# A change to a kernel

A Trainium2 kernel in raw Bass. Each change is traced through the code before it is run; then its result is given, and at the end why.

## The inputs

From the reference program:

~~~python
kernel_name = 'mk_flamingo_gated_d1_seqx_r2_9a6f6f'
~~~

The reference program's inputs, by name, type and shape:

~~~text
x: float32 [4, 1024, 1024]
ctx_1024: float32 [4, 1024, 512]
g_xattn: float32 [1]
g_ffn: float32 [1]
L0_xattn_in_proj_w: float32 [1024, 512]
L0_xattn_conv_w: float32 [1024, 1, 4]
L0_xattn_conv_b: float32 [1024]
L0_xattn_x_proj_w: float32 [64, 1024]
L0_xattn_dt_proj_w: float32 [1024, 32]
L0_xattn_dt_proj_b: float32 [1024]
L0_xattn_A_log: float32 [1024, 16]
L0_xattn_D: float32 [1024]
L0_ffn_router_w: float32 [1024, 16]
L0_ffn_router_b: float32 [16]
L0_ffn_expert_w: float32 [1024, 1024]
L0_ffn_expert_b: float32 [1024]
~~~

## The kernel

This version passes the check below. Parts that the changes do not touch are left out, as marked.

~~~python
from contextlib import ExitStack
import numpy as np
import concourse.bass as bass
from concourse import mybir
ALU = mybir.AluOpType
ACT = mybir.ActivationFunctionType
AX = mybir.AxisListType
F32 = mybir.dt.float32
U32 = mybir.dt.uint32
BF16 = mybir.dt.bfloat16
P = 128
B, L, D = 4, 1024, 1024
DM = 512
KC = DM // P
E = D // P
NS = 16
R = 32
TAPS = 4
HB = 2
T = L // HB
TT = T // P
NC = B * HB
NX = 16
TOPK = B * L // NX
EPS = 1e-5
GN = 2
GQ = NS // GN
G = E * GQ
QN = 2
QG = NS // QN
NQ = 4
QW = NS // NQ
NG = E * QG
NU = E * NS
NST = 8
NDB = 3
BITS = 30
HALO = TAPS - 1
IN_SLOT = [-79, -74] + [GQ * j - 85 for j in range(2, E)]
XIN_AT = CONV_AT = 3
IN_FIRST = [-63, -59, -54, -50, -46, -42, -37, -29]
HALO_SLOT, SILU_SLOT = [-24], [-22]
XP_SLOT, LOW_SLOT = [-20, -20, -19, -19], [-16]
DTP_SLOT = [GQ * e - 9 for e in range(E)]
SP_SLOT = [GQ * e - 7 for e in range(E)]
DTU_SLOT = [GQ * e - 5 for e in range(E)]
DCP_SLOT = [GQ * e - 2 for e in range(E)]
POOL_GROUPS = [g for g in range(NG) if g % QG in (1, 4, 7)]
DVE_GROUPS = [g for g in range(NG) if g not in POOL_GROUPS]
BM_SLOT = [g - 3 if g in POOL_GROUPS else max(g - 1, 0) for g in range(NG)]
NP = NG // 2
CM_SLOT = [2 * i + 2 for i in range(NP)]
SUM_SLOT = [g - g % 2 + 4 for g in range(NG)]
DIAG_SLOT = [GQ * e + 1 for e in range(E)]
SZ_SLOT = [5, 37]
SZT_SLOT = [GQ * e + 9 for e in range(5)] + [43, 48, 65]
SZC_SLOT = [s + 1 for s in SZT_SLOT]
Y_SLOT = [GQ * e + 11 for e in range(E)]
X2_SLOT = [s + 1 for s in Y_SLOT]
LN2_SLOT = [82 + 16 * t for t in range(TT)]
SQ_SLOT = [s + 1 for s in LN2_SLOT]
RS_SLOT = [s + 2 for s in LN2_SLOT]
XF_SLOT = [s + 5 for s in LN2_SLOT]
XFP_SLOT = [91 + 8 * f for f in range(2 * TT)]
XFT_SLOT = [s + 3 for s in XFP_SLOT]
LG_SLOT = [106 + 16 * t for t in range(TT)]
LGA_SLOT = [s + 2 for s in LG_SLOT]
SMI_SLOT, EXP_SLOT, SMO_SLOT, ST_SLOT = [LG_SLOT[-1] + 4], [LG_SLOT[-1] + 6], [LG_SLOT[-1] + 8], [LG_SLOT[-1] + 10]
UNIT_SLOT = [104 + 8 * i for i in range(2 * TT)]
STEP_SLOT = [s + k for s in UNIT_SLOT for k in (0, 1, 1, 2, 3, 3, 4, 5)]
UO_SLOT = [s + 7 for s in UNIT_SLOT]
SLOTTED = 2
NRING, NPIECE = 5, 3
NSLOT, NEARLY = 15, 9
def at(slots, g, h):
    return [(i, h - s // G) for i, s in enumerate(slots) if s % G == g and 0 <= h - s // G < NC]
def at_in(late_by, h, g):
    tasks = [(j, k) for j, k in at([s + late_by for s in IN_SLOT], g, h) if k > 1]
    if h == 0:
        tasks += [(j, 1) for j, s in enumerate(IN_FIRST) if s + late_by == g - G]
    return tasks
def n(h, K, k):
    return min(h * K + k, NC * K)
def wait(eng, sem, value):
    if value > 0:
        eng.wait_ge(sem, value)
def n_made(groups, h, g):
    return n(h, len(groups), sum(k <= g for k in groups))
def bank_of(h, k):
    return (h * NU + k) % NDB
def mamba_moe(nc, x, ctxT, g_xattn, g_ffn, winT, conv_w, conv_b, xpT, dtpT, dt_b, a_log, dvec,
              router_w, router_b, expert_w, expert_b, consts, row_masks, out):
    with ExitStack() as ctx:
        def sb(name, shape, dt=F32):
            return ctx.enter_context(nc.sbuf_tensor(name, shape, dt))
        def bank(name):
            return ctx.enter_context(nc.psum_tensor(name, [P, 512], F32))
        def sem(name):
            return ctx.enter_context(nc.semaphore(name))
        bc_dram = nc.dram_tensor("bc_scratch", [NC + 1, 2 * NS, T], F32, kind="Internal").ap()
        x2_dram = nc.dram_tensor("x2_scratch", [NC, P, TT, D], F32, kind="Internal").ap()
        prod_dram = nc.dram_tensor("product_scratch", [NC, P, TT, D], F32, kind="Internal").ap()
        win = [sb(f"win{i}", [P, KC, P]) for i in range(2)]
        xp = sb("xp", [P, E, 2 * R])
        dtp = [sb(f"dtp{i}", [R, P]) for i in range(2)]
        cw = sb("cw", [P, E, TAPS])
        cb = sb("cb", [P, E])
        dtb = sb("dtb", [P, E])
        an = sb("an", [P, E * NS])
        dv = sb("dv", [P, E])
        rw = sb("rw", [P, E, NX])
        rb = sb("rb", [1, NX])
        one = sb("one", [1, P])
        gg = sb("gg", [P, 2])
        tg = sb("tg", [P, 2])
        con = sb("con", [P, P])
        ident = con[:]
        csc = sb("csc", [P, 3])
        dvt = sb("dvt", [P, E])
        ddiag = sb("ddiag", [P, P])
        mhalf = sb("mhalf", [P, 1])
        ctx_sb = sb("ctx_sb", [P, KC, T])
        xt = sb("xt", [P, TT, D // 2])
        sz = sb("sz", [P, E // 2, T])
        halo = sb("halo", [P, E, HALO])
        halw = [sb(f"halw{i}", [P, E, HALO - i]) for i in range(HALO)]
        u = [sb(f"u{i}", [P, E, T]) for i in range(2)]
        steps = sb("steps", [P, 2, T])
        dt = [steps[:, i, :] for i in range(2)]
        dtu = [sb(f"dtu{i}", [P, T]) for i in range(2)]
# ... lines 131 to 142 left out
        coef = szT[1][:, 0:TT * NC].rearrange("p (t c) -> p t c", t=TT)
        stats = [sb("stats0", [P, TT, 2, 6]), szT[0][:, 224:224 + 12 * TT].rearrange("p (t a s) -> p t a s", t=TT, a=2)]
        ln1 = sb("ln1", [P, B, 2, E])
        mv2 = sb("mv2", [P, TT, 2])
        ve2 = sb("ve2", [P, TT])
        rs2 = sb("rs2", [P, TT])
        nm2 = sb("nm2", [P, TT])
        nb2 = sb("nb2", [P, TT])
        sums = sb("sums", [P, 2, TT])
        unread = sb("unread", [P, D], BF16)
        lg = sb("lg", [P, TT, NX])
        mx = sb("mx", [P, TT])
        sm = sb("sm", [P, TT])
        rc = sb("rc", [P, TT])
        S_tok = sb("S_tok", [P, TT, NC, NX])
        small = sb("small", [P, 16])
        bits = sb("bits", [P, 4], U32)
        bbc = sb("bbc", [P, NS, T])
        cbc = sb("cbc", [P, NS, T])
        pairs += [sb(f"states{i}", [P, 2 * QN, T]) for i in range(2, NST // 2)]
        states = [t[:, QN * i:QN * (i + 1), :] for t in pairs for i in range(2)]
        pDec = [bank(f"pDec{i}") for i in range(NDB)]
        pU = bank("pU")
        pY = bank("pY")
        pA = bank("pA")
        pD = bank("pD")
        pM = bank("pM")
        pIn = [pY, pM, *pDec, pU, pD, pA]
        win_first = [win[0][:], win[1][:], *(xfT[:, i] for i in range(2)), *(t.rearrange("p (k t) -> p k t", k=KC) for t in (*dt, *(t[:] for t in dtu)))]
        s_w = sem("weights_in")
        s_wf = [sem(f"win_first{j}_in") for j in range(E)]
        s_uf = sem("u_first_ready")
        s_c = sem("constants_ready")
        s_ctx = sem("context_in")
        s_dtp = [sem("dtp0_in"), sem("dtp1_in")]
        s_win = [sem("win0_in"), sem("win1_in")]
        s_x = sem("x_in")
        s_bcw = sem("bc_written")
        s_bq = [sem(f"b{q}_in") for q in range(NQ)]
        s_cq = [sem(f"c{q}_in") for q in range(NQ)]
        s_x2w = sem("x2_written")
        s_xr = [sem("x2_back0"), sem("x2_back1")]
        s_in = sem("inproj_done")
        s_xp = sem("xproj_done")
        s_dtm = sem("dtproj_done")
        s_ns = sem("states_summed")
        s_szp = sem("gate_turned")
        s_szs = sem("turned_gate_on_chip")
        s_xfp = sem("xf_transposed")
        s_lgm = sem("logits_done")
        s_lga = sem("logits_on_chip")
        s_xin = sem("xin_ready")
        s_u = sem("u_ready")
        s_low = sem("xproj_on_chip")
        s_sp = sem("step_size_ready")
        s_dec = sem("decay_ready")
        s_xf = sem("xf_ready")
        s_xfT = sem("xfT_ready")
        s_sz = sem("gate_ready")
        s_ex = sem("router_exp")
        s_cv = sem("conv_taps")
        s_hw = sem("halo_products")
        s_hal = sem("halo_added")
        s_bmd = sem("input_ready_dve")
        s_bmp = sem("input_ready_pool")
        s_scan = sem("scan_done")
        s_carry = sem("carry_saved")
        s_y = sem("y_ready")
        s_diag = sem("diagonal_ready")
        s_skip = sem("skip_added")
        s_stage = [sem(f"stage{i}_in") for i in range(2 * E)]
        s_ln1 = sem("ln1_steps")
        s_ln1v = sem("ln1_variance")
        s_ln1b = sem("ln1_done")
        s_rs1 = sem("ln1_rstd")
        s_zx = sem("gate_in")
        s_bn = sem("ln2_steps")
        s_rs2 = sem("ln2_rstd")
        s_sq = sem("ln2_squares")
        s_pr = sem("ln2_pow")
        s_sm = sem("softmax_steps")
        s_sto = sem("scores_ready")
        s_dt = sem("dt_ready")
        s_dcp = sem("dtu_in_psum")
        s_hc = sem("states_times_c")
        s_x2 = sem("x2_ready")
        s_srt = sem("scores_turned")
        s_b = sem("search_step")
        s_cnt = sem("counts_summed")
        s_sel = sem("selection_step")
        s_sp2 = sem("selection_sums")
        s_mask = sem("masks_in")
        s_big = sem("expert_bias_in")
        s_wk = [sem(f"expert_ring{i}_in") for i in range(NRING)]
        s_wres = sem("expert_weights_in")
        s_moe = sem("product_steps")
        s_pe = sem("product_on_chip")
        s_pw = sem("product_written")
        s_ld = [sem(f"tile{i}_back") for i in range(NSLOT)]
        s_o1 = sem("product_biased")
        s_o = sem("tile_done")
        s_st = [sem(f"out{i}_written") for i in range(NSLOT + 1)]
        block = ctx.enter_context(nc.Block())
        NW = 11
        EXP = "exp_and_others"
        def spread(t2):
            return t2[:].rearrange("p (a t) -> p a t", a=1).broadcast_to([P, QN, T])
        def tiles_of(t):
            return [t[:, 2 * i:2 * i + 2, :].rearrange("p s t -> p (s t)") for i in range(t.shape[1] // 2)]
        stage = [x for t in (bbc, *pairs, cbc, sz) for x in tiles_of(t)]
        stage += tiles_of(xt) + [xr[0][:], xr[1][:]] + tiles_of(wk)
        x_rows = x.rearrange("(b h) t d -> b (h t) d", h=HB)
        STAGED_B, STAGED_C = NS // 4, NS // 4 + NST // 2 + NS // 4
        STAGED_G = STAGED_C + E // 8
        def eT(e):
            return slice(e * P, (e + 1) * P)
        ebias = steps[:].rearrange("p a t -> p (a t)")
        masks = pairs[1][:, 3, :][:, 0:2 * P + NC]
        same_expert = masks[:, 0:P]
        earlier = masks[:, P:2 * P]
        seg_of = masks[:, 2 * P:2 * P + NC]
        x_last = [xt, ctx_sb]
        wres = bbc[:].rearrange("p s t -> p (s t)").rearrange("p (k d) -> p k d", k=E)
        product_last = tiles_of(wk) + [xr[0][:], xr[1][:]]
        p_last = [*pDec, pM]
        back = [x for t in (cbc, pairs[2], pairs[3], u[0], sz, bbc, u[1]) for x in tiles_of(t)]
        pr, x2b = back[0::2], back[1::2]
        srt, junk, gtm, eqm, cum, sele, ones = (pairs[i // 4][:, i % 4, :] for i in range(7))
        @block.sync
        def _(sp):
            def w(dst, src):
                sp.dma_start(dst, src).then_inc(s_w, 16)
            def load_ctx(h):
                wait(sp, s_in, n(h, E, 0))
                sp.dma_start(ctx_sb[:], ctxT[h]).then_inc(s_ctx, 16)
            def load_win(h, j):
                wait(sp, s_in, n(h, E, j - 1))
                sp.dma_start(win[j % 2][:], winT[j]).then_inc(s_win[j % 2], 16)
            def store_x2(h, part):
                if h < NC - 1:
                    wait(sp, s_x2, n(h, E, (part + 1) * (E // 2)))
                    sp.dma_start(x2_dram[h, :, :, part * 512:(part + 1) * 512], xt[:]).then_inc(s_x2w, 16)
            def load_dtp(h, e):
                wait(sp, s_dtm, n(h, E, e - 1))
                sp.dma_start(dtp[e % 2][:], dtpT[e]).then_inc(s_dtp[e % 2], 16)
            def load_gate(h, part):
                wait(sp, s_szp, n(h, E, part * (E // 2)))
                if h == 0 and part == 0:
                    sp.wait_ge(s_ln1, 2 * STAGED_G)
                src = x_rows[h // HB].rearrange("(e p) d -> p e d", p=P)[
                    :, part * (E // 2):(part + 1) * (E // 2), h % HB * T:(h % HB + 1) * T]
                sp.dma_start(sz[:], src).then_inc(s_zx, 16)
            def load_stage(i):
                for k in range(2 * i, 2 * i + 2):
                    sp.dma_start(stage[k], x_rows[k // E, (k % E) * P:(k % E + 1) * P, :]).then_inc(s_stage[i], 16)
            def load_x(h, part):
                if h == 0 and part == 0:
                    sp.wait_ge(s_ln1, 4 * E)
                if h == NC - 1 and part:
                    sp.wait_ge(s_in, n(NC, E, 0))
                else:
                    wait(sp, s_x2w, n(h, 32, 16 * part))
                sp.dma_start(x_last[part if h == NC - 1 else 0][:], x[h].rearrange("(t p) d -> p t d", p=P)[
                    :, :, part * 512:(part + 1) * 512]).then_inc(s_x, 16)
            def load_xr(h, t):
                if h == NC - 1:
                    return
                if t == 0:
                    wait(sp, s_x2w, n(h, 32, 32))
                else:
                    wait(sp, s_xfp, n(h, 2 * TT, 2 * (t - 1)))
                sp.dma_start(xr[t % 2][:], x2_dram[h, :, t, :]).then_inc(s_xr[t % 2], 16)
            def load_step(h, i):
                if h < NC - 1:
                    c = n(h, 2 * TT * E, i)
                    k = i % E
                    hh = i // E % 2
                    wait(sp, s_moe, c - NRING + 1)
                    sp.dma_start(wk[:, c % NRING, :], expert_w[k * P:(k + 1) * P, hh * 512:(hh + 1) * 512]) \
                        .then_inc(s_wk[c % NRING], 16)
            def store_unit(h, i):
                if h < NC - 1:
                    wait(sp, s_pe, n(h, 2 * TT, i + 1))
                    sp.dma_start(prod_dram[h, :, i // 2, i % 2 * 512:(i % 2 + 1) * 512], stg[:]).then_inc(s_pw, 16)
            def store_bc(h):
                wait(sp, s_low, n(h, 1, 1))
                sp.dma_start(bc_dram[h], xpr[R:2 * R, :]).then_inc(s_bcw, 16)
                wait(sp, s_bcw, n(h, 16, 16))
            def broadcast(dst, h, row):
                src = bc_dram[h, row:row + QW, :].rearrange("s t -> (s t)")
                src = src.rearrange("(a f) -> a f", a=1).broadcast_to([P, QW * T])
                return sp.dma_start(dst.rearrange("p s t -> p (s t)"), src)
            def load_b(h, q):
                wait(sp, s_scan, n(h - 1, NU, NS * (E - 1) + QW * q + QN + 1))
                broadcast(bbc[:, QW * q:QW * (q + 1), :], h, QW * q).then_inc(s_bq[q], 16)
            def load_c(h, q):
                wait(sp, s_hc, n(h, NP, q + 1 - NQ))
                broadcast(cbc[:, QW * q:QW * (q + 1), :], h, NS + QW * q).then_inc(s_cq[q], 16)
            WIN_SLOT = [IN_SLOT[j] - G + 1 for j in (E - 2, E - 1)] + [IN_SLOT[j] + 1 for j in range(E - 2)]
            WIN_FIRST = [None, None] + [IN_FIRST[j] + 1 + G for j in range(E - 2)]
            GATE_SLOT = [2, 34]
            STX_SLOT = [37, 5 + G]
            LX_SLOT = [7, 39]
            XR_SLOT = [12 + G, 21 + G] + [XFP_SLOT[1] + 1, XFP_SLOT[3] + 1]
            WK_SLOT = [s - 3 for s in STEP_SLOT]
            UW_SLOT = [s + 1 for s in UO_SLOT]
            CTX_SLOT = [IN_SLOT[-1] - G + 2]
            STB_SLOT = [LOW_SLOT[0] + 1]
            DTW_SLOT = [DTP_SLOT[e] - 15 for e in range(E)]
            LB_SLOT = [-6, -4, -2, 0]
            LC_SLOT = [-3, -1, 1, 3]
            def side(h, g):
                for i, k in at(WIN_SLOT, g, h):
                    if k > 1:
                        load_win(k, i)
                if h == 0 and g in WIN_FIRST:
                    load_win(1, WIN_FIRST.index(g))
                for i, k in at(DTW_SLOT, g, h):
                    load_dtp(k, i)
                for i, k in at(GATE_SLOT, g, h):
                    load_gate(k, i)
                for i, k in at(STX_SLOT, g, h):
                    store_x2(k, i)
                for i, k in at(LX_SLOT, g, h):
                    load_x(k, i)
                for i, k in at(XR_SLOT, g, h):
                    load_xr(k, i)
                for i, k in at(CTX_SLOT, g, h):
                    load_ctx(k)
                for i, k in at(WK_SLOT, g, h):
                    load_step(k, i)
                for i, k in at(UW_SLOT, g, h):
                    store_unit(k, i)
                for i, k in at(STB_SLOT, g, h):
                    store_bc(k)
                for i, k in at(LB_SLOT, g, h):
                    load_b(k, i)
                for i, k in at(LC_SLOT, g, h):
                    load_c(k, i)
            def half(h):
                for g in range(G):
                    side(h, g)
            load_ctx(0)
            sp.dma_start(win_first[0], winT[0]).then_inc(s_wf[0], 16)
            w(con[:], consts)
            for dst, src in ((cw, conv_w), (cb, conv_b), (dtb, dt_b), (dv, dvec), (xp, xpT), (al, a_log),
                             (rw, router_w)):
                w(dst if dst is al else dst[:], src)
            w(rb[:], router_b.rearrange("(a s) -> a s", a=1))
            w(gg[:, 0:1], g_xattn.rearrange("(a s) -> a s", a=1).broadcast_to([P, 1]))
            w(gg[:, 1:2], g_ffn.rearrange("(a s) -> a s", a=1).broadcast_to([P, 1]))
            for j in range(1, E):
                sp.dma_start(win_first[j], winT[j]).then_inc(s_wf[j], 16)
                load_stage(j - 1)
            load_dtp(0, 0)
            load_dtp(0, 1)
            for i in range(E - 1, 2 * E):
                load_stage(i)
            load_win(1, 0)
            load_win(1, 1)
            load_ctx(1)
            store_bc(0)
            sp.wait_ge(s_ln1, 2 * STAGED_B)
            for q in range(3):
                load_b(0, q)
            sp.wait_ge(s_ln1, 2 * STAGED_C)
            for q in range(2):
                load_c(0, q)
            load_dtp(0, 2)
            for h in range(NC):
                half(h)
            sp.wait_ge(s_bmd, n(NC, len(DVE_GROUPS), 0))
            sp.wait_ge(s_bmp, n(NC, len(POOL_GROUPS), 0))
            for k in range(E):
                sp.dma_start(wres[:, k, :], expert_w[k * P:(k + 1) * P, :]).then_inc(s_wres, 16)
            for h in range(NC, NC + 2):
                half(h)
            def load_back(i):
                h, t = divmod(i, TT)
                sp.wait_ge(s_pw, 16 * 2 * (i + 1))
                sp.dma_start(pr[i], prod_dram[h, :, t, :]).then_inc(s_ld[i], 16)
                sp.dma_start(x2b[i], x2_dram[h, :, t, :]).then_inc(s_ld[i], 16)
            sp.wait_ge(s_hc, n(NC, NP, 0))
            sp.wait_ge(s_ns, n(NC, NG, 0))
            sp.wait_ge(s_szp, n(NC, E, 0))
            sp.wait_ge(s_x2w, n(NC - 1, 32, 0))
            sp.dma_start(masks, row_masks).then_inc(s_mask, 16)
            sp.dma_start(ebias, expert_b.rearrange("(a f) -> a f", a=1).broadcast_to([P, D])).then_inc(s_big, 16)
            for i in range(NEARLY):
                load_back(i)
            sp.wait_ge(s_moe, n(NC, 2 * TT * E, 0))
            for i in range(NEARLY, NSLOT):
                load_back(i)
            for i in range(NC * TT):
                h, t = divmod(i, TT)
                sp.wait_ge(s_o, i + 1)
                slot = i % NSLOT if h < NC - 1 else NSLOT
                sp.dma_start(out[h, t * P:(t + 1) * P, :], product_last[t] if h == NC - 1 else pr[slot]).then_inc(s_st[slot], 16)
            for i in range(NSLOT):
                sp.wait_ge(s_st[i], 16 * len(range(i, NC * TT - TT, NSLOT)))
            sp.wait_ge(s_st[NSLOT], 16 * TT)
        @block.tensor
        def _(pe):
            def inproj(h, j, gates):
                wait(pe, s_szs, gates)
                if j == 0:
                    wait(pe, s_ctx, n(h, 16, 16))
                    wait(pe, s_low, n(h, 1, 0))
                else:
                    wait(pe, s_cv, n(h, HALO * E, HALO * j))
                wait(pe, s_win[j % 2], n(h - 1, 16 * E // 2, 16 * (j // 2 + 1)))
                for part in range(KC):
                    mm = pe.matmul(pA[:], win[j % 2][:, part, :], ctx_sb[:, part, :],
                                   start=(part == 0), stop=(part == KC - 1))
                mm.then_inc(s_in, 1)
            def xproj(h, part, gates):
                wait(pe, s_szs, gates)
                if part == 0:
                    wait(pe, s_u, n(h, 1, 0))
                for e in range(part * 2, part * 2 + 2):
                    mm = pe.matmul(pA[0:2 * R, :], xp[:, e, :], u[h % 2][:, e, :], start=(e == 0), stop=(e == E - 1))
                if part == 3:
                    mm.then_inc(s_xp, 1)
            def dtproj(h, e):
                wait(pe, s_low, n(h, 1, 1))
                wait(pe, s_dtp[e % 2], n(h, 16 * E // 2, 16 * (e // 2 + 1)))
                wait(pe, s_sp, n(h, E, e))
                pe.matmul(pD[:], dtp[e % 2][:], xpr[0:R, :], start=True, stop=True).then_inc(s_dtm, 1)
            def sum_states(h, g):
# ... lines 472 to 479 left out
                for i in range(QN):
                    for t in range(TT):
                        mm = pe.matmul(pY[:, eT(t)], states[g % NST][:, i, eT(t)], ident, start=False,
                                       stop=(q == QG - 1 and i == QN - 1 and t == TT - 1), is_transpose=True)
                mm.then_inc(s_ns, 1)
            def turn_gate(h, e, taps, lows):
                wait(pe, s_sz, n(h, E, e + 1))
                wait(pe, s_cv, taps)
                wait(pe, s_low, lows)
                wait(pe, s_szs, n(h, E, e))
                for t in range(TT):
                    mm = pe.transpose(pA[:, eT(t)], sz[:, e % (E // 2), eT(t)], ident)
                mm.then_inc(s_szp, 1)
            def turn_xf(h, f, steps_read, logits_before):
                t = f // 2
                last = h == NC - 1
                wait(pe, s_xf, n(h, TT, t + 1))
                wait(pe, s_sp, steps_read)
                wait(pe, s_lga, logits_before)
                wait(pe, s_xfT, n(h, 2 * TT, max(f - 1, 0) if last else f))
                if last and f == 1:
                    wait(pe, s_szs, n(NC, E, 0))
                for k in range(4):
                    mm = pe.transpose((pA if last and f % 2 else pD)[:, eT(k)], xr[t % 2][:, eT(4 * (f % 2) + k)], ident)
                mm.then_inc(s_xfp, 1)
            def piece_of(h, f):
                if h == NC - 1:
                    return u[1][:, f, :].rearrange("p (k t) -> p k t", k=4)
                return xfT[:, (h * 2 * TT + f) % NPIECE]
            def logits(h, t, steps_read):
                wait(pe, s_xfT, n(h, 2 * TT, 2 * t + 2))
                wait(pe, s_sp, steps_read)
                pe.matmul(pD[:, 0:NX], one[:], rb[:], start=True, stop=False)
                for f in range(2):
                    piece = piece_of(h, 2 * t + f)
                    for k in range(4):
                        mm = pe.matmul(pD[:, 0:NX], piece[:, k, :], rw[:, 4 * f + k, :],
                                       start=False, stop=(f == 1 and k == 3))
                mm.then_inc(s_lgm, 1)
            def product_step(h, i, bank=pM):
# ... lines 520 to 522 left out
                if k == 0:
                    wait(pe, s_pe, n(h, 2 * TT, unit) if bank is pM else 0)
                if k % 4 == 0:
                    wait(pe, s_xfT, n(h, 2 * TT, 2 * t + k // 4 + 1))
                if h == NC - 1:
                    pe.wait_ge(s_wres, 16 * E)
                    weights = wres[:, k, hh * 512:(hh + 1) * 512]
                else:
                    wait(pe, s_wk[c % NRING], 16 * (c // NRING + 1))
                    weights = wk[:, c % NRING, :]
                pe.matmul(bank[:], piece_of(h, 2 * t + k // 4)[:, k % 4, :], weights, start=(k == 0), stop=(k == E - 1)) \
                    .then_inc(s_moe, 1)
            def latest(slots, g):
                when, i, k = max(((s % G) if (s % G) <= g else (s % G) - G, i, s // G + (0 if (s % G) <= g else 1))
                                 for i, s in enumerate(slots))
                return i, k
            def side(h, g):
                e, ke = latest(SZT_SLOT, g)
                gates = n(h - ke, E, e + 1)
                for j, k in at_in(0, h, g):
                    inproj(k, j, gates)
                for i, k in at(XP_SLOT, g, h):
                    xproj(k, i, gates)
                for e, k in at(DTP_SLOT, g, h):
                    f, kf = latest(XFP_SLOT, g)
                    wait(pe, s_xfT, n(h - kf, 2 * TT, f + 1))
                    dtproj(k, e)
                late(h, g)
            def taps_before(h, g):
                if h == 0 and g < IN_SLOT[0] % G:
                    return HALO * (E + sum(s + G < g for s in IN_FIRST))
                j, k = latest(IN_SLOT, g)
                return n(h - k, HALO * E, HALO * (j + 1))
            def late(h, g):
                for i, k in at(SUM_SLOT, g, h):
                    sum_states(k, i)
                for e, k in at(SZT_SLOT, g, h):
                    turn_gate(k, e, taps_before(h, g), n(k, 1, 2 if SZT_SLOT[e] > XP_SLOT[0] + G else 1))
                e, ke = latest(SP_SLOT, g)
                steps_read = n(h - ke, E, e + 1)
# ... lines 563 to 567 left out
                for i, k in at(STEP_SLOT, g, h):
                    if k < NC - 1 or i < SLOTTED * 2 * E:
                        product_step(k, i)
            def half(h):
                for g in range(G):
                    side(h, g)
# ... lines 574 to 612 left out
        def _(act):
            def xin_ready(h, j, bank=pA):
                wait(act, s_in, n(h, E, j + 1))
                wait(act, s_skip, n(h - 2, E, j + 1))
                if h % HB == 0:
                    nc.scalar.copy(halo[:, j, :], bank[:, T - HALO:T])
                nc.scalar.activation(u[h % 2][:, j, :], bank[:], ACT.Identity, bias=cb[:, j:j + 1],
                                     scale=cw[:, j, HALO:HALO + 1]).then_inc(s_xin, 1)
            def silu_u(h):
                wait(act, s_cv, n(h, HALO * E, HALO * E))
                if h % HB:
                    wait(act, s_hal, (h // HB + 1) * HALO)
                uu = u[h % 2][:].rearrange("p e t -> p (e t)")
                nc.scalar.activation(uu, uu, ACT.Silu).then_inc(s_u, 1)
            def low(h, bank=pA):
                wait(act, s_xp, n(h, 1, 1))
                wait(act, s_dtm, n(h, E, 0))
                wait(act, s_bcw, n(h, 16, 0))
                nc.scalar.activation(xpr[:], bank[0:2 * R, :], ACT.Copy, scale=csc[0:2 * R, 2:3]).then_inc(s_low, 1)
            def softplus(h, e):
                wait(act, s_dtm, n(h, E, e + 1))
                wait(act, s_dt, n(h, E, e - 1))
                wait(act, s_dec, n(h, NU, NS * (e - 1)))
                nc.scalar.activation(dt[e % 2], pD[:], ACT.Softplus, bias=dtb[:, e:e + 1]).then_inc(s_sp, 1)
            def dtu_copy(h, e):
                wait(act, s_dt, n(h, E, e + 1))
                wait(act, s_bmd, n_made(DVE_GROUPS, h, QG * e - 1))
                nc.scalar.copy(pU[:], dtu[e % 2][:]).then_inc(s_dcp, 1)
            def keep_carry(h, g):
                e, q = divmod(g, QG)
                wait(act, s_scan, n(h, NU, QN * (g + 1)))
                nc.scalar.copy(carry[:, e, q * QN:(q + 1) * QN], states[g % NST][:, :, T - 1]).then_inc(s_carry, 1)
            def decays(h, g):
                e = g // GQ
                if g % GQ == 0:
                    wait(act, s_sp, n(h, E, e + 1))
                for i in range(GN):
                    k = g * GN + i
                    if k % QN == 1:
                        if k >= 2 * QN and h % HB == 0:
                            keep_carry(h, k // QN - 2)
                        elif k < 2 * QN and h % HB == 1:
                            keep_carry(h - 1, NG - 2 + k // QN)
                    wait(act, s_scan, n(h, NU, k - NDB + 1))
                    nc.scalar.activation(pDec[bank_of(h, k)][:], dt[e % 2], ACT.Exp, scale=an[:, k:k + 1]).then_inc(s_dec, 1)
            def diagonal(h, e):
                wait(act, s_skip, n(h, E, e))
                nc.scalar.activation(ddiag[:], ident, ACT.Copy, scale=dvt[:, e:e + 1]).then_inc(s_diag, 1)
            def gate_out(h, e):
                wait(act, s_szp, n(h, E, e + 1))
                wait(act, s_y, n(h, E, e - 1))
                if h == 0 and e == 1:
                    act.wait_ge(s_ln1b, 2)
                nc.scalar.copy(szT[(e + 1) % 2][:], pA[:]).then_inc(s_szs, 1)
            def row_mean(h, t):
                k = n(h, 3 * TT, 3 * t)
                wait(act, s_xr[t % 2], n(h, 16 * TT // 2, 16 * (t // 2 + 1)))
                nc.scalar.activation(unread[:], xr[t % 2][:], ACT.Copy, accum_out=sums[:, 0, t:t + 1]).then_inc(s_bn, 1)
                act.wait_ge(s_bn, k + 1)
                nc.scalar.activation(nm2[:, t:t + 1], sums[:, 0, t:t + 1], ACT.Copy, scale=-1.0 / D).then_inc(s_bn, 1)
            def row_variance(h, t):
                act.wait_ge(s_bn, n(h, 3 * TT, 3 * t) + 2)
                nc.scalar.activation(unread[:], xr[t % 2][:], ACT.Square, bias=nm2[:, t:t + 1],
                                     accum_out=sums[:, 1, t:t + 1]).then_inc(s_sq, 1)
                act.wait_ge(s_sq, n(h, TT, t + 1))
                nc.scalar.activation(ve2[:, t:t + 1], sums[:, 1, t:t + 1], ACT.Copy, scale=1.0 / D,
                                     bias=EPS).then_inc(s_bn, 1)
            def norm_x2(h, t):
                wait(act, s_rs2, n(h, TT, t + 1))
                bias, scale = nb2[:, t:t + 1], rs2[:, t:t + 1]
                if h == NC - 1:
                    act.wait_ge(s_xfp, n(h, 2 * TT, 2 * (t - 1)))
                    for part in range(2):
                        z = nc.scalar.activation(xr[t % 2][:, part * 512:(part + 1) * 512], x_last[part][:, t, :], ACT.Identity,
                                                 bias=bias, scale=scale)
                else:
                    z = nc.scalar.activation(xr[t % 2][:], xr[t % 2][:], ACT.Identity, bias=bias, scale=scale)
                z.then_inc(s_xf, 1)
            def xfT_out(h, f):
                wait(act, s_xfp, n(h, 2 * TT, f + 1))
                if h == NC - 1:
                    if f == 0:
                        act.wait_ge(s_skip, n(h, E, E))
                    nc.scalar.copy(u[1][:, f, :], (pA if f % 2 else pD)[:]).then_inc(s_xfT, 1)
                else:
                    p = n(h, 2 * TT, f)
                    t0, f0 = divmod(p - NPIECE, 2)
                    wait(act, s_lgm, t0 + 1)
                    wait(act, s_moe, (2 * t0 + 1) * E + 4 * (f0 + 1))
                    nc.scalar.copy(xfT[:, p % NPIECE].rearrange("p k t -> p (k t)"), pD[:]).then_inc(s_xfT, 1)
            def unit_out(h, i, bank=pM):
                done = n(h, 2 * TT, i)
                wait(act, s_moe, E * (done + 1))
                if h == NC - 1:
                    t = i // 2
                    if t >= 2:
                        act.wait_ge(s_xfp, n(NC, 2 * TT, 0))
                    dst = product_last[t][:, i % 2 * 512:(i % 2 + 1) * 512]
                else:
                    wait(act, s_pw, 16 * done)
                    dst = stg[:]
                nc.scalar.copy(dst, bank[:]).then_inc(s_pe, 1)
            def gate_silu(h, part):
                wait(act, s_zx, n(h, 32, 16 * (part + 1)))
                act.wait_ge(s_ln1b, 2 if h >= HB else 1)
                for i in range(E // 2):
                    e = part * (E // 2) + i
                    nc.scalar.activation(sz[:, i, :], sz[:, i, :], ACT.Silu, bias=ln1[:, h // HB, 1, e:e + 1],
                                         scale=ln1[:, h // HB, 0, e:e + 1]).then_inc(s_sz, 1)
            def logits_out(h, t):
                wait(act, s_lgm, n(h, TT, t + 1))
                if t == 0:
                    wait(act, s_sto, n(h, 1, 0))
                nc.scalar.copy(lg[:, t, :], pD[:, 0:NX]).then_inc(s_lga, 1)
            def router_exp(h):
                wait(act, s_sm, n(h, 3, 1))
                for t in range(TT):
                    z = nc.scalar.activation(lg[:, t, :], lg[:, t, :], ACT.Exp, bias=mx[:, t:t + 1])
                z.then_inc(s_ex, 1)
            def scores(h):
                wait(act, s_sm, n(h, 3, 3))
                for t in range(TT):
                    z = nc.scalar.activation(S_tok[:, t, h, :], lg[:, t, :], ACT.Copy, scale=rc[:, t:t + 1])
                z.then_inc(s_sto, 1)
            def late(h, g):
                for e, k in at(SZC_SLOT, g, h):
                    gate_out(k, e)
                for f, k in at(XFT_SLOT, g, h):
                    xfT_out(k, f)
                for t, k in at(LGA_SLOT, g, h):
                    logits_out(k, t)
                for t, k in at(XF_SLOT, g, h):
                    norm_x2(k, t)
                for t, k in at(LN2_SLOT, g, h):
                    if k < NC - 1:
                        row_mean(k, t)
                for t, k in at(SQ_SLOT, g, h):
                    if k < NC - 1:
                        row_variance(k, t)
                for _, k in at(EXP_SLOT, g, h):
                    router_exp(k)
                for _, k in at(ST_SLOT, g, h):
                    scores(k)
                for i, k in at(UO_SLOT, g, h):
                    if k < NC - 1 or i < 2 * SLOTTED:
                        unit_out(k, i)
            def half(h):
                for g in range(G):
                    if h < NC:
                        decays(h, g)
                    for e, k in at(DIAG_SLOT, g, h):
                        diagonal(k, e)
                    for j, k in at_in(XIN_AT, h, g):
                        xin_ready(k, j)
                    for _, k in at(LOW_SLOT, g, h):
                        low(k)
                    for e, k in at(DCP_SLOT, g, h):
                        dtu_copy(k, e)
                    late(h, g)
                    steps_due = at(SP_SLOT, g, h)
                    silus = at(SILU_SLOT, g, h)
                    gates = at(SZ_SLOT, g, h)
                    for e, k in steps_due:
                        softplus(k, e)
                    for _, k in silus:
                        silu_u(k)
                    for part, k in gates:
                        gate_silu(k, part)
                    if steps_due or silus or gates:
                        nc.scalar.preload_act_table_set(EXP)
            act.wait_ge(s_w, 16 * NW)
            nc.scalar.activation(al, al, ACT.Exp).then_inc(s_c, 1)
            nc.scalar.activation(tg[:], gg[:], ACT.Tanh).then_inc(s_c, 1)
            nc.scalar.preload_act_table_set(EXP)
            act.wait_ge(s_c, 6)
            def silu_first(j):
                act.wait_ge(s_cv, HALO * (j + 1))
                nc.scalar.activation(u[0][:, j, :], u[0][:, j, :], ACT.Silu).then_inc(s_uf, 1)
            for j in range(E):
                xin_ready(0, j, pIn[j])
                if j:
                    silu_first(j - 1)
            silu_first(E - 1)
# ... lines 796 to 810 left out
        def _(dve):
            def conv(h, j, i, bank=pA):
                if i == 0:
                    wait(dve, s_xin, n(h, E, j + 1))
                else:
                    dve.wait_ge(s_cv, n(h, HALO * E, HALO * j + i))
                dst = u[h % 2][:, j, HALO - i:T]
                nc.vector.scalar_tensor_tensor(out=dst, in0=bank[:, 0:T - HALO + i], scalar=cw[:, j, i:i + 1], in1=dst,
                                               op0=ALU.mult, op1=ALU.add).then_inc(s_cv, 1)
            def times_b(h, g):
                e, q = divmod(g, QG)
                wait(dve, s_dcp, n(h, E, e + 1))
                if e == 0:
                    wait(dve, s_bq[q // 2], n(h, 16, 16))
                wait(dve, s_ns, n(h, NG, g - NST + 1))
                nc.vector.tensor_tensor(states[g % NST], spread(pU), bbc[:, QN * q:QN * (q + 1), :], ALU.mult) \
                    .then_inc(s_bmd, 1)
            def scan_of(h, k):
                g, i = divmod(k, QN)
                e, q = divmod(g, QG)
                if i == 0:
                    if g in POOL_GROUPS:
                        wait(dve, s_bmp, n_made(POOL_GROUPS, h, g))
                    else:
                        wait(dve, s_bmd, n_made(DVE_GROUPS, h, g))
                wait(dve, s_dec, n(h, NU, k + 1))
                st = states[g % NST][:, i, :]
                nc.vector.tensor_tensor_scan(st, pDec[bank_of(h, k)][:], st,
                                             0.0 if h % HB == 0 else carry[:, e, k % NS:k % NS + 1],
                                             ALU.mult, ALU.add).then_inc(s_scan, 1)
            def y_out(h, e):
                wait(dve, s_ns, n(h, NG, QG * (e + 1)))
                wait(dve, s_szs, n(h, E, e + 1))
                nc.vector.tensor_tensor(pY[:], pY[:], szT[(e + 1) % 2][:], ALU.mult).then_inc(s_y, 1)
            def add_x(h, e):
                wait(dve, s_y, n(h, E, e + 1))
                part, i = divmod(e, E // 2)
                if i == 0:
                    wait(dve, s_x, n(h, 32, 16 * (part + 1)))
                xe = x_last[part if h == NC - 1 else 0][:, :, eT(i)]
                nc.vector.tensor_tensor(xe, pY[:].rearrange("p (t d) -> p t d", t=TT), xe, ALU.add).then_inc(s_x2, 1)
            def ln1_stats(i):
# ... lines 853 to 864 left out
            def ln1_variance(rows, pairs):
                dve.wait_ge(s_ln1, 2 * pairs)
                nc.vector.tensor_scalar(ve1[:, rows, :], mv1[:, rows, :, 1], EPS, None, ALU.add).then_inc(s_ln1v, 1)
            def ln1_bias(rows, k):
                dve.wait_ge(s_rs1, k)
                nc.vector.scalar_tensor_tensor(out=ln1[:, rows, 1, :], in0=mv1[:, rows, :, 0], scalar=-1.0,
                                               in1=ln1[:, rows, 0, :], op0=ALU.mult, op1=ALU.mult).then_inc(s_ln1b, 1)
                dve.wait_ge(s_ln1b, k)
            def ln2_stats(h, t):
# ... lines 874 to 885 left out
            def softmax_in(h):
                dve.wait_ge(s_lga, n(h, TT, TT))
                nc.vector.tensor_reduce(mx[:], lg[:], AX.X, ALU.max, negate=True).then_inc(s_sm, 1)
            def softmax_out(h):
                wait(dve, s_ex, n(h, 1, 1))
                nc.vector.tensor_reduce(sm[:], lg[:], AX.X, ALU.add).then_inc(s_sm, 1)
                dve.wait_ge(s_sm, n(h, 3, 2))
                wait(dve, s_sto, n(h, 1, 0))
                nc.vector.reciprocal(rc[:], sm[:]).then_inc(s_sm, 1)
            def late(h, g):
                for e, k in at(Y_SLOT, g, h):
                    y_out(k, e)
                for t, k in at(LN2_SLOT, g, h):
                    if k == NC - 1:
                        ln2_stats(k, t)
                for _, k in at(SMI_SLOT, g, h):
                    softmax_in(k)
                for _, k in at(SMO_SLOT, g, h):
                    softmax_out(k)
            def add_xs(h, g):
                for e, k in at(X2_SLOT, g, h):
                    add_x(k, e)
            def half(h):
                for g in range(G):
# ... lines 910 to 920 left out
                    late(h, g)
                    if h == 0 and g in LATE_STATS:
                        ln1_stats(LATE_STATS[g])
                    if h == 0 and g == 8:
                        ln1_variance(slice(1, B), 2 * E)
                    if h == 0 and g == 10:
                        ln1_bias(slice(1, B), 2)
            nc.vector.memset(one[:], 1.0)
# ... lines 929 to 939 left out
            LATE_STATS = {g: i for g, i in zip((1, 2, 3, 5, 6), range(11, 2 * E))}
# ... lines 941 to 961 left out
            def search(i):
                dve.wait_ge(s_b, i * 4 + 2)
                nc.vector.tensor_tensor(cand, thr, bit, ALU.bitwise_or).then_inc(s_b, 1)
                dve.wait_ge(s_b, i * 4 + 3)
                nc.vector.tensor_scalar(junk, srt, cand.bitcast(F32), 0.0, ALU.is_ge, ALU.add,
                                        accum_out=small[:, 0:1]).then_inc(s_b, 1)
                dve.wait_ge(s_cnt, i + 1)
                nc.vector.scalar_tensor_tensor(out=step, in0=pD[:, 0:1], scalar=float(TOPK), in1=bit,
                                               op0=ALU.is_ge, op1=ALU.mult).then_inc(s_b, 1)
                dve.wait_ge(s_b, i * 4 + 5)
                nc.vector.tensor_scalar(bit, bit, 1, None, ALU.logical_shift_right)
                nc.vector.tensor_tensor(thr, thr, step, ALU.bitwise_or).then_inc(s_b, 1)
# ... lines 974 to 997 left out
            def biased(i):
                h, t = divmod(i, TT)
                slot = i % NSLOT
                if h == NC - 1:
                    dve.wait_ge(s_pe, n(NC, 2 * TT, 0))
                    product = product_last[t]
                else:
                    dve.wait_ge(s_ld[slot], 32 * (i // NSLOT + 1))
                    product = pr[slot]
                nc.vector.tensor_tensor(product, product, ebias, ALU.add).then_inc(s_o1, 1)
            def finish(i):
# ... lines 1009 to 1012 left out
                if h == NC - 1:
                    for part in range(2):
                        product = product_last[t][:, part * 512:(part + 1) * 512]
                        z = nc.vector.scalar_tensor_tensor(out=product, in0=product, scalar=scale, in1=x_last[part][:, t, :],
                                                           op0=ALU.mult, op1=ALU.add)
                else:
                    z = nc.vector.scalar_tensor_tensor(out=pr[slot], in0=pr[slot], scalar=scale, in1=x2b[slot],
                                                       op0=ALU.mult, op1=ALU.add)
# ... lines 1021 to 1027 left out
        def _(pool):
            def step_times_u(h, e):
                wait(pool, s_sp, n(h, E, e + 1))
                wait(pool, s_dcp, n(h, E, e - 1))
                nc.gpsimd.tensor_tensor(dtu[e % 2][:], dt[e % 2], u[h % 2][:, e, :], ALU.mult).then_inc(s_dt, 1)
            def times_b(h, g):
                e, q = divmod(g, QG)
                wait(pool, s_dt, n(h, E, e + 1))
                if e == 0:
                    wait(pool, s_bq[q // 2], n(h, 16, 16))
                wait(pool, s_ns, n(h, NG, g - NST + 1))
                nc.gpsimd.tensor_tensor(states[g % NST], spread(dtu[e % 2]), bbc[:, QN * q:QN * (q + 1), :], ALU.mult) \
                    .then_inc(s_bmp, 1)
            def times_c(h, i):
                e, q = divmod(i, NQ)
                if e == 0:
                    wait(pool, s_cq[q], n(h, 16, 16))
                if h % HB == 0:
                    wait(pool, s_carry, h // HB * NG + 2 * (i + 1))
                else:
                    wait(pool, s_scan, n(h, NU, QW * (i + 1)))
                st = pairs[i % (NST // 2)][:]
                nc.gpsimd.tensor_tensor(st, st, cbc[:, QW * q:QW * (q + 1), :], ALU.mult).then_inc(s_hc, 1)
            def add_halo(h):
                wait(pool, s_cv, n(h, HALO * E, HALO * E))
                for i in range(HALO):
                    tap = cw[:, :, i:i + 1].broadcast_to([P, E, HALO - i])
                    nc.gpsimd.tensor_tensor(halw[i][:], halo[:, :, i:HALO], tap, ALU.mult).then_inc(s_hw, 1)
                for i in range(HALO):
                    pool.wait_ge(s_hw, h // HB * HALO + (i + 1))
                    if i:
                        pool.wait_ge(s_hal, h // HB * HALO + i)
                    dst = u[h % 2][:, :, 0:HALO - i]
                    nc.gpsimd.tensor_tensor(dst, dst, halw[i][:], ALU.add).then_inc(s_hal, 1)
            def rstd2(h, t):
                wait(pool, s_bn, n(h, 3 * TT, 3 * t + 3))
                nc.gpsimd.tensor_tensor(rs2[:, t:t + 1], ve2[:, t:t + 1], mhalf[:], ALU.pow).then_inc(s_pr, 1)
                pool.wait_ge(s_pr, n(h, TT, t + 1))
                nc.gpsimd.tensor_tensor(nb2[:, t:t + 1], nm2[:, t:t + 1], rs2[:, t:t + 1], ALU.mult).then_inc(s_rs2, 1)
            def late(h, g):
                for i, k in at(CM_SLOT, g, h):
                    times_c(k, i)
                for t, k in at(RS_SLOT, g, h):
                    rstd2(k, t)
            def half(h):
                for g in range(G):
# ... lines 1074 to 1077 left out
                    for e, k in at(DTU_SLOT, g, h):
                        step_times_u(k, e)
                    if h == 0 and g == 8:
                        ln1_rstd(slice(1, B), 2)
                    for _, k in at(HALO_SLOT, g, h):
                        if k % HB:
                            add_halo(k)
            pool.wait_ge(s_c, 6)
            def ln1_rstd(rows, k):
                pool.wait_ge(s_ln1v, k)
                nc.gpsimd.tensor_tensor(ln1[:, rows, 0, :], ve1[:, rows, :], mhalves[:, rows, :], ALU.pow).then_inc(s_rs1, 1)
            ln1_rstd(slice(0, 1), 1)
            step_times_u(0, 0)
# ... lines 1091 to 1096 left out
def _row_masks():
    seg, ex = np.arange(P) // NX, np.arange(P) % NX
    same = ex[:, None] == ex[None, :]
    early = same & (seg[:, None] < seg[None, :])
    of = seg[:, None] == np.arange(NC)[None, :]
    return np.concatenate([same, early, of], axis=1).astype(np.float32)
def by_block(w):
    return np.moveaxis(w.reshape(E, P, *w.shape[1:]), 0, 1)
def kernel(**inputs):
# ... lines 1106 to 1131 left out
    args = [nc.dram_tensor(f"in_{k}", v.shape, mybir.dt.from_np(v.dtype), kind="ExternalInput").ap()
            for k, v in arrays.items()]
    o = nc.dram_tensor("out", (NC, T, D), F32, kind="ExternalOutput").ap()
# ... lines 1135 to 1138 left out
~~~

## The check

Each version is built for the chip and then run in the instruction-level simulator with its race detector on. The run must end, and the outputs must be finite and agree with the reference within bounds. A version can fail by a data race, a semaphore race, a deadlock, NaN or inf, wrong values, a read of memory that it has not written, or a refusal by the build. The simulator fills memory that was never written with NaN and refuses most reads of bytes that still belong to an earlier tile. The race detector takes semaphore waits and drains, with what follows from them, as order. Queue order serves between TensorE's matmuls and transposes, except in the row-tile case below; on another engine it does not order a compute instruction's write after an earlier compute instruction's read, whatever the distance. It also counts as data races, when nothing orders them, two engines on one PSUM bank and 32-partition quadrant, reads included; two matmuls from different row tiles of one tiling mode into one bank and quadrant; and two Pool instructions in which different Q7 cores both read or both write the same 16 partitions, the cores being counted from each operand's start partition. A wait on an engine's compute instruction covers its earlier compute instructions. Most reads of SBUF or PSUM bytes last written under another tensor's name are refused, padding included.

## Change 1, to the kernel above

~~~diff
--- before.py
+++ after.py
@@ -52,7 +52,7 @@
 CM_SLOT = [2 * i + 2 for i in range(NP)]
 SUM_SLOT = [g - g % 2 + 4 for g in range(NG)]
 DIAG_SLOT = [GQ * e + 1 for e in range(E)]
-SZ_SLOT = [5, 37]
+SZ_SLOT = [5, 13, 29, 45]
 SZT_SLOT = [GQ * e + 9 for e in range(5)] + [43, 48, 65]
 SZC_SLOT = [s + 1 for s in SZT_SLOT]
 Y_SLOT = [GQ * e + 11 for e in range(E)]
@@ -286,12 +286,13 @@
                 wait(sp, s_dtm, n(h, E, e - 1))
                 sp.dma_start(dtp[e % 2][:], dtpT[e]).then_inc(s_dtp[e % 2], 16)
             def load_gate(h, part):
-                wait(sp, s_szp, n(h, E, part * (E // 2)))
+                wait(sp, s_szp, n(h, E, 2 * (part - 1)) if h or part else 0)
                 if h == 0 and part == 0:
                     sp.wait_ge(s_ln1, 2 * STAGED_G)
                 src = x_rows[h // HB].rearrange("(e p) d -> p e d", p=P)[
-                    :, part * (E // 2):(part + 1) * (E // 2), h % HB * T:(h % HB + 1) * T]
-                sp.dma_start(sz[:], src).then_inc(s_zx, 16)
+                    :, 2 * part:2 * (part + 1), h % HB * T:(h % HB + 1) * T]
+                place = part % 2 * 2
+                sp.dma_start(sz[:, place:place + 2, :], src).then_inc(s_zx, 16)
             def load_stage(i):
                 for k in range(2 * i, 2 * i + 2):
                     sp.dma_start(stage[k], x_rows[k // E, (k % E) * P:(k % E + 1) * P, :]).then_inc(s_stage[i], 16)
@@ -340,7 +341,7 @@
                 broadcast(cbc[:, QW * q:QW * (q + 1), :], h, NS + QW * q).then_inc(s_cq[q], 16)
             WIN_SLOT = [IN_SLOT[j] - G + 1 for j in (E - 2, E - 1)] + [IN_SLOT[j] + 1 for j in range(E - 2)]
             WIN_FIRST = [None, None] + [IN_FIRST[j] + 1 + G for j in range(E - 2)]
-            GATE_SLOT = [2, 34]
+            GATE_SLOT = [44 - G, 2, 18, 34]
             STX_SLOT = [37, 5 + G]
             LX_SLOT = [7, 39]
             XR_SLOT = [12 + G, 21 + G] + [XFP_SLOT[1] + 1, XFP_SLOT[3] + 1]
@@ -359,6 +360,8 @@
                     load_win(1, WIN_FIRST.index(g))
                 for i, k in at(DTW_SLOT, g, h):
                     load_dtp(k, i)
+                if h == 0 and g == 2:
+                    load_gate(0, 0)
                 for i, k in at(GATE_SLOT, g, h):
                     load_gate(k, i)
                 for i, k in at(STX_SLOT, g, h):
@@ -713,11 +716,11 @@
                     dst = stg[:]
                 nc.scalar.copy(dst, bank[:]).then_inc(s_pe, 1)
             def gate_silu(h, part):
-                wait(act, s_zx, n(h, 32, 16 * (part + 1)))
+                wait(act, s_zx, n(h, 64, 16 * (part + 1)))
                 act.wait_ge(s_ln1b, 2 if h >= HB else 1)
-                for i in range(E // 2):
-                    e = part * (E // 2) + i
-                    nc.scalar.activation(sz[:, i, :], sz[:, i, :], ACT.Silu, bias=ln1[:, h // HB, 1, e:e + 1],
+                for e in range(2 * part, 2 * part + 2):
+                    gate = sz[:, e % (E // 2), :]
+                    nc.scalar.activation(gate, gate, ACT.Silu, bias=ln1[:, h // HB, 1, e:e + 1],
                                          scale=ln1[:, h // HB, 0, e:e + 1]).then_inc(s_sz, 1)
             def logits_out(h, t):
                 wait(act, s_lgm, n(h, TT, t + 1))
~~~

### Trace

1. Hunks in order.
 - `SZ_SLOT` goes from two entries to four, [5, 13, 29, 45]: the ScalarE slots of `gate_silu(h, part)`, part 0..3.
 - `load_gate`: a quarter (2 blocks of `sz`) per DMA, at `place` 0 or 2; wait on `s_szp` changed; increments `s_zx`.
 - `GATE_SLOT` becomes [44 - G, 2, 18, 34]; with G = E*GQ = 8*8 = 64 that is [-20, 2, 18, 34].
 - `side`: an extra `load_gate(0, 0)` at h == 0, g == 2.
 - `gate_silu`: waits n(h, 64, 16(part+1)) on `s_zx`, works on e = 2part, 2part+1 at `sz[:, e % 4]`.

2. When each load is issued. `at` returns (i, h - s // G) where s % G == g and 0 <= k < NC = 8. For -20: s % 64 = 44, s // 64 = -1, so k = h + 1: at g = 44 of half h, `load_gate(h+1, 0)`. For h = 0..6 that gives k = 1..7; h = 7 gives k = 8, excluded. k = 0 would need h = -1, and the explicit `load_gate(0, 0)` at h == 0, g == 2 supplies it, before part 1 of the same g. The order on the SP queue is (0,0),(0,1) at g=2, (0,2) at 18, (0,3) at 34, (1,0) at 44, (1,1) at 66, and so on. Each (h, part) is loaded once: 4 per half, 64 increments of `s_zx` per half. n(h, 64, 16(part+1)) = 64h + 16(part+1), which matches.

3. Values of the `s_szp` wait: n(h, 8, 2(part-1)) = 8h + 2part - 2. For part 0 of h >= 1 it is 8h - 2; the cap min(.., 64) does not bite. (0,0) waits 0, by the conditional; (0,1) waits 0.
 Place 0 holds e = 0,1 (part 0) and e = 4,5 (part 2); place 2 holds e = 2,3 and 6,7. The load of part p overwrites the blocks of part p-2, that is e = 2(p-2), 2(p-2)+1, whose turn is complete when `s_szp` >= 8h + 2(p-2)+2 = 8h + 2p - 2. For part 0: the previous half's part 2, e = 4,5, done at 8(h-1)+6 = 8h - 2. For part 1: e = 6,7 of h-1, done at 8h + 0. All exact. `s_szp` is incremented by the last transpose of `turn_gate`, on TensorE in program order, and the earlier transposes' reads are covered. Is e order monotone? `SZT_SLOT` = [9,17,25,33,41,43,48,65], increasing, with e = 7 at 65 being g = 1 of the next half. Next half's e = 0 is at 9, after it. The turn count is in order.

4. Do other users touch `sz`? `stage` lists `tiles_of(sz)`: the stage tiles held in `sz` for the first-layer statistics. `stage` order: bbc has NS/2 = 8 tiles, `pairs` (4 of them, 2*QN = 4 states each, 2 tiles each) 8, cbc 8, so sz starts at tile 24, with 2 tiles (24, 25). `load_stage(i)` puts tiles 2i, 2i+1, so i = 12 is sz. STAGED_C = 4 + 4 + 4 = 12, STAGED_G = 12 + 1 = 13. The wait `s_ln1 >= 26` covers i = 12 if `ln1_stats` adds 2 per i, as the other waits indicate (its body is left out). The wait sits only at (0,0). (0,1) follows it on the same SP sequencer, after a blocking wait, so it is covered. The explicit load precedes the loop over `GATE_SLOT` in `side`, so yes.
 At the end, `back` uses `tiles_of(sz)` after `s_szp >= 64` on SP, which follows the last turn; all loads are read by then.

5. Is that first wait a deadlock? LATE_STATS assigns i = 11..15 to g = 1, 2, 3, 5, 6 of half 0 on VectorE: i = 12 at g = 2. The old code also issued it at g = 2 in half 0 with the same wait. SP at g = 2 blocks until VectorE passes g = 2, whose stats wait on stage 12, loaded before the loop. What SP was to issue earlier is unchanged. `load_c(0, 2)`, `load_c(0, 3)` are at slots 1 and 3, handled after. Same as before for this point.

6. `s_zx` as a semaphore with two DMAs in flight. The Trainium skill's DMA page warns that two DMAs in flight on one semaphore may let a later one's engine completions fill an earlier one's count. Before: part 1's load waited on `s_szp` 8h+4, which needs part 0 gated and turned, so only one load at a time was in flight. Now: (0,0) and (0,1) are issued back to back, the second with a wait of 0. `gate_silu(0,0)` waits `s_zx >= 16`. That value can be made up of increments of either DMA.
 Is this a semaphore race as the check counts it, "a wait that different increments can meet"? The wait for 16 could be met by (0,1)'s 16 alone, if the two DMAs are unordered. The skill says completion is not FIFO per issuing engine; no wait lies between the two issues. Does anything else order them? `load_gate(0,1)` calls `wait(sp, s_szp, 0)`, which emits nothing as value > 0 fails. `store_x2`, `load_x` come later. So nothing.

7. Does the passing code do this elsewhere on one semaphore? `s_w`: 11 DMAs together, waited at the total 16*NW only: safe. `s_stage[i]`: two DMAs, the total presumably. `s_ld`: 32 waited in total. `load_win` uses alternating semaphores `s_win[j % 2]`; `s_xr`, `s_dtp` alternate too; `s_bq`/`s_cq` one per quarter. `s_x`: `load_x(h, 0)` then (h, 1); part 1 waits on `s_x2w` n(h,32,16), whose store waits `s_x2` of the first four blocks, which waited on `s_x` of part 0: serialized. In the last half part 1 waits `s_in` n(NC,E,0) = 64, which is early; x_last[1] is loaded at slot 39, and part 0 at 7. Is (7,0) complete there? SP passed STX slot 37 for h = 7, but `store_x2` skips h = 7. So `load_x(7,1)` at g = 39 waits only on `s_in >= 64`, a value met before. Other SP waits between g = 7 and g = 39 may order it: in the passing code `load_gate(7,1)` at 34 waited `s_szp`. `load_c(7..)`: not at k = 8. `load_dtp(7, e)`: slots GQ*e - 24, e = 7 at 32, waits `s_dtm` n(7,8,6). `dtproj` e=5 at slot 31 waits `s_sp`, then `softplus` waits `s_dt` and `s_dec`, which leads through scans to `sum_states` (partly left out), whose pY reuse probably waits on `s_x2` of earlier blocks; `add_x(7,0)` at slot 12 waits `s_x` of (7,0) on VectorE, and the scans at later g follow it in the VectorE queue. So decays at e = 4 imply it. Transitively ordered. The design clearly keeps semaphores to one loading step at a time.

8. Later pairs. (h,1) waits 8h at g = 2 of half h, i.e. `turn_gate(h-1, 7)` done. Is (h,0), issued at g = 44 of h-1, completed by then in provable order? (h,0)'s consumer is `gate_silu(h,0)` at g = 5 of half h, later. The turns behind `s_szp >= 8h` do not read (h,0)'s data. (h,2) waits 8h+2, which does imply (h,0) and its gate turned; is (h,1) implied? (h,2) waits only e = 0,1 turned, at slot 17; `gate_silu(h,1)` at slot 13 is on ScalarE before `gate_out` for e = 1 (18), but the turn of e = 1 waits `s_szs` n(h,8,1) from slot 10, before 13. So (h,1) may still be in flight when (h,2) is issued.

9. Would the increments differ as seen by the wait? `gate_silu(0,0)` waits 16 while (0,0) and (0,1) are both outstanding. 16 may be reached with eight from each, or all of (0,1). The first two transfers have the same size, so by luck the data may have landed, but the detector looks at order, not at luck. A wait met with eight from each leaves `sz[:, 0:2]` unordered against ScalarE's read, which would also be a data race on the same bytes.

10. Remaining places. `gate_silu` order: slots 5, 13, 29, 45; turns of e at 9,17 | 25,33 | 41,43 | 48,65. Part 0 at 5 precedes 9; part 1 at 13 precedes 25; part 2 at 29 precedes 41; part 3 at 45 precedes 48. `turn_gate` waits `s_sz` 8h+e+1, with one increment per e: matches. `turn_gate` reads `sz[:, e % 4]`, matching `place`.
 Deadlock: (h,2) at 18 needs turn e = 1 at 17; (h,3) at 34 needs e = 3 at 33; (h+1,0) at 44 needs 8(h+1) - 2, e = 5 at 43; (h+1,1) at 66 needs e = 7 at 65. All are behind their producers in slot order. The table preload after `gates` still fires. `s_ln1b` waits at value 1 for h < 2: unchanged. DMA shapes: `sz[:, place:place+2, :]` is [128, 2, 512], source [128, 2, 512]: legal.

11. Weighing: slots, counts and buffer reuse close. The open item is `s_zx` shared by two loads in flight with no order between them, met by the `s_zx >= 16` wait of `gate_silu(0, 0)`. It holds on every schedule as an ordering fault, at half 0, g = 2 to 5. The forecast is a semaphore race; a data race on `sz` is the second reading of the same fault.

Verdict before the run: it fails with a semaphore race (chance of passing: 7 in 100).

### Result

The version failed with a semaphore race.

~~~text
SemaphoreRace: Activation (I-10424) waits for semaphore $177 gate_in >= 16, which can be met by SP (I-131) (incremented it to 16) and also by SP (I-132) (incremented it to 32): on hardware the wait may pass after either.
~~~

## Trying a fix

Steps 6 and 11 found it. In the message I-10424 is the `s_zx` wait for 16 in `gate_silu(0, 0)`, and I-131 and I-132 are the increments of `load_gate(0, 0)` and `load_gate(0, 1)`. Each of the two loads in flight gets its own semaphore.

~~~diff
--- before.py
+++ after.py
@@ -216,5 +216,5 @@
         s_ln1b = sem("ln1_done")
         s_rs1 = sem("ln1_rstd")
-        s_zx = sem("gate_in")
+        s_zx = [sem(f"gate_in{i}") for i in range(2)]
         s_bn = sem("ln2_steps")
         s_rs2 = sem("ln2_rstd")
@@ -293,5 +293,5 @@
                     :, 2 * part:2 * (part + 1), h % HB * T:(h % HB + 1) * T]
                 place = part % 2 * 2
-                sp.dma_start(sz[:, place:place + 2, :], src).then_inc(s_zx, 16)
+                sp.dma_start(sz[:, place:place + 2, :], src).then_inc(s_zx[part % 2], 16)
             def load_stage(i):
                 for k in range(2 * i, 2 * i + 2):
@@ -717,5 +717,5 @@
                 nc.scalar.copy(dst, bank[:]).then_inc(s_pe, 1)
             def gate_silu(h, part):
-                wait(act, s_zx, n(h, 64, 16 * (part + 1)))
+                wait(act, s_zx[part % 2], n(h, 32, 16 * (part // 2 + 1)))
                 act.wait_ge(s_ln1b, 2 if h >= HB else 1)
                 for e in range(2 * part, 2 * part + 2):
~~~

Each semaphore rises by 32 per half. The next load of the same parity waits for turns that follow the previous one's gate: 8h + 2 for part 2, 8h + 4 for part 3, 8h + 6 and 8h + 8 for the next half's parts. So one load per semaphore is in flight. One more semaphore is used; `$177` plus the later ones stays below 256. A hidden fault in the left-out lines is the remaining, small risk. Chance of passing: 92 in 100.

The patched version passed the check.

The run confirms the separate semaphores; a chip did not run the patched version. The patch cures the fault: each wait now counts loads of one parity, and an earlier load of that parity has landed before the next is issued. It adds no wait, so both quarters may still be in flight, and gives up one more semaphore.

## Why change 1 failed

The rule is that a wait for a count is sound when an increment it did not count is ordered after the wait or after the counted ones. It comes from how DMAs complete: the Trainium skill's DMA page says completion is not FIFO per issuing engine, and reports stale partitions when two in-flight DMAs share a semaphore. That was not run for this kernel. Before the change, part 1 waited for `part * (E // 2)` = 4 turned gates, which need part 0 loaded and gated.

The trace in hindsight. Step 6 decided it, with the wait of 0 and the shared `s_zx`.

Step 5 is false in "handled after" for `load_c(0, 2)`: `LC_SLOT` puts it at slot 1, before g = 2; of the two, `load_c(0, 3)`, slot 3, comes after.

Step 7 is false in "decays at e = 4", which are not in the chain it builds: `softplus(7, 4)` waits `s_dec` for the decays of e = 0 to 2. These already lead to scans behind `add_x(7, 0)`, if the left-out lines of VectorE's `half` keep slot order.

Step 8 is false for the (h,1)/(h,2) pair, shown here in half 0: it overlooks the `s_cv` wait of `turn_gate`. There `turn_gate(0, 1)` waits `s_cv` for 3·(8 + 4) = 36, which needs `xin_ready(1, 3)` at slot 17, behind `gate_silu(0, 1)` at slot 13 on ScalarE, so (0,1) has landed before (0,2) is issued. The (0,0)/(0,1) pair of step 6 stands.

Step 4 rested on the left-out `ln1_stats`, and step 7 guessed with "presumably" and "probably". The data race on `sz` of step 9 is the same fault; the patched version passed without it.

To carry over. When a load is split so that two DMAs can be in flight, check whether they share a semaphore and whether a wait for a partial total can be met by the later one. If it can, give each in-flight buffer its own semaphore, wait for the total of both, or issue the second load only after the first has landed.
